# A change to a kernel

A Trainium2 kernel in Tile for eight cores. Each change is traced through the code before it is run; then its result is given, and at the end why.

## The inputs

From the reference program:

~~~python
kernel_name = 'mk_conv_preact_d2_conv_nhwc768_r2_1bedc6'
~~~

The reference program's inputs, by name, type and shape, before any split over the cores:

~~~text
x: bfloat16 [2, 48, 48, 384]
L0_conv_registers: bfloat16 [16, 384]
L0_conv_qkv_w: bfloat16 [1152, 384]
L0_conv_qkv_b: bfloat16 [1152]
L0_conv_out_w: bfloat16 [384, 384]
L0_conv_out_b: bfloat16 [384]
L1_conv_router_w: bfloat16 [4, 384]
L1_conv_router_b: bfloat16 [4]
L1_conv_fc1_w: bfloat16 [4, 96, 384]
L1_conv_fc1_b: bfloat16 [4, 96]
L1_conv_fc2_w: bfloat16 [4, 384, 96]
L1_conv_fc2_b: bfloat16 [4, 384]
~~~

## The kernel

This version passes the check below.

~~~python
import numpy as np
from concourse import mybir, bass
from concourse.libnrt import get_dma_mask_from_physical, PhysicalAddress, logical_to_physical_core_id
BF = mybir.dt.bfloat16
F32 = mybir.dt.float32
ACT = mybir.ActivationFunctionType
ALU = mybir.AluOpType
AX = mybir.AxisListType
POOL = mybir.EngineType.Pool
NPB = mybir.dt.np(BF)
NEG = -1.0e30
G = [list(range(8))]
SCALE = 1.0 / float(np.sqrt(np.float32(32.0)))
KS = [0, 7, 14, 21, 28, 35, 41]
SN = [126] * 5 + [108, 126]
HALF = [[(0, 0, 10), (1, 4, 17), (2, 11, 24), (3, 18, 24)],
        [(3, 24, 31), (4, 25, 38), (5, 32, 44), (6, 38, 48)]]
def input_shard_spec():
    return {"x": ("core_a", ("core_b", "hbm"), None, None)}
def _clip(v, lo, hi):
    return max(lo, min(hi, v))
def _consts():
    bfc = np.zeros((128, 606), np.float32)
    bfc[:, 0:128] = np.eye(128)
    for j in range(4):
        for kc in range(7):
            for kr in range(18):
                bfc[32 * j + kr, 128 + kc * 18 + kr] = 1
                bfc[32 * j + 18 + kc, 128 + kc * 18 + kr] = 1
    r = np.arange(128)
    bfc[0:96, 510:606] = np.eye(96)
    bfc[96, 510:606] = 1
    bfc[:, 254:382] = ((r[:, None] % 64) // 16 == r[None, :] // 32)
    bfc[:, 382:510] = (r[:, None] // 32 == np.arange(128)[None, :] % 64 // 16)
    fc = np.zeros((128, 144), np.float32)
    fc[:, 0:128] = (r[:, None] // 4 == r[None, :] // 4) / (2304.0 * 12)
    for a in range(4):
        fc[:, 128 + 4 * a:128 + 4 * a + a] = -1e-37
    mr = np.zeros((4, 128, 1008), np.float32)
    for p in range(4):
        A = np.full((18, 12), NEG)
        for q in range(12):
            s = _clip(12 * p + q - 3, 0, 41)
            for kr in range(18):
                if kr < 12:
                    R = 12 * p + kr
                elif kr < 15:
                    R = 12 * p + 12 + kr - 12 if p < 3 else -1
                else:
                    R = 12 * p - 3 + kr - 15 if p > 0 else -1
                if s <= R < s + 7:
                    A[kr, q] = 0
        col = 0
        for half in HALF:
            for t, a, b in half:
                for qc in range(a, b):
                    s = _clip(qc - 3, 0, 41)
                    for j in range(4):
                        mr[p, 32 * j:32 * j + 18, col:col + 12] = A
                        for i in range(7):
                            ok = s <= KS[t] + i < s + 7
                            mr[p, 32 * j + 18 + i, col:col + 12] = 0 if ok else NEG
                    col += 12
        assert col == 1008
    return bfc.astype(NPB), fc, mr.astype(NPB)
def _target(arm, r):
    node = arm.node_id_4
    ph = logical_to_physical_core_id(arm.logical - arm.logical % 8 + r, node)
    return ph, PhysicalAddress.from_phys(ph, node_id=node)
def kernel(tc, ins, outs):
    nc = tc.nc
    out = outs[0]
    xf = ins["x"][:].rearrange("b h w c -> (b h w) c")
    of = out[:].rearrange("b h w c -> (b h w) c")
    bfc_np, fc_np, mr_np = _consts()
    bfc_d = nc.inline_tensor(bfc_np, name="bfc_d")
    fc_d = nc.inline_tensor(fc_np, name="fc_d")
    mr_d = nc.inline_tensor(mr_np, name="mr_d")
    V, A, P, T, S = nc.vector, nc.scalar, nc.gpsimd, nc.tensor, nc.sync
    ET = mybir.EngineType
    with (
        tc.sbuf_pool(name="cst", bufs=1) as cst,
        tc.sbuf_pool(name="wk", bufs=1) as wk,
        tc.sbuf_pool(name="rot", bufs=2) as rot,
        tc.psum_pool(name="ps", bufs=2) as pp,
    ):
        def psS():
            return pp.tile([128, 2, 512], F32, name="pS", tag="s", bufs=2)
        def psM():
            return pp.tile([128, 512], F32, name="pM", tag="mm", bufs=2)
        def psO(tag):
            return pp.tile([128, 512], F32, name="p" + tag, tag=tag, bufs=1)
        def wide(p):
            return p[:].rearrange("p a b -> p (a b)").bitcast(BF)
        bfc = cst.tile([128, 606], BF, name="bfc")
        wn = cst.tile([128, 9, 384], BF, name="wn")
        xt = cst.tile([97, 6, 384], BF, name="xt")
        xh = cst.tile([96, 4, 384], BF, name="xh")
        brow = cst.tile([12, 128], BF, name="brow")
        rg = cst.tile([16, 384], BF, name="rg")
        fc = cst.tile([128, 144], F32, name="fc")
        mr = cst.tile([128, 1008], BF, name="mr")
        won = cst.tile([128, 3, 384], BF, name="won")
        f1n = cst.tile([128, 3, 384], BF, name="f1n")
        f2n = cst.tile([128, 3, 4, 96], BF, name="f2n")
        rw = cst.tile([4, 384], BF, name="rw")
        rb = cst.tile([1, 4], BF, name="rb")
        rb6 = cst.tile([1, 6, 4], BF, name="rb6")
        obp = cst.tile([128, 3], BF, name="obp")
        f2x = cst.tile([128, 384], BF, name="f2x")
        qw = ins["L0_conv_qkv_w"][:].rearrange("(t p) c -> p t c", p=128)
        S.dma_start(out=xt[0:96, :, :], in_=xf.rearrange("(i p) c -> p i c", p=96))
        A.preload_act_table_set("natural_log_exp_and_others")
        A.dma_start(out=bfc[:], in_=bfc_d[:])
        A.dma_start(out=wn[:, 0:2, :], in_=qw[:, 0:2, :])
        A.dma_start(out=wn[:, 2:4, :], in_=qw[:, 2:4, :])
        pid = S.partition_id()
        p4 = pid % 4
        P.dma_start(out=brow[0:9, :], in_=ins["L0_conv_qkv_b"][:].rearrange("(t p) -> t p", p=128))
        P.dma_start(out=rg[:], in_=ins["L0_conv_registers"][:])
        P.dma_start(out=fc[:], in_=fc_d[:])
        f2p = cst.tile([128, 3, 3, 128], BF, name="f2p")
        def perm_f2(ct):
            P.tensor_copy(f2p[:, ct].rearrange("p m (e r) -> p e m r", r=32), f2n[:, ct].rearrange("p e (m r) -> p e m r", r=32))
        ident = bfc[:, 0:128]
        maskL = bfc[:, 128:254]
        regm = bfc[:, 254:382]
        krm = bfc[:, 382:510]
        ident1 = bfc[0:97, 510:606]
        ones = cst.tile([128, 512], BF, name="ones")
        V.memset(ones[:], 1.0)
        half_ = cst.tile([128, 1], F32, name="mhalf")
        V.memset(half_[:], -0.5)
        def p3(ap, ct):
            return ap.rearrange("p (a t) -> p a t", t=3)[:, :, ct]
        xT = cst.tile([128, 3, 48, 18], BF, name="xT")
        bT = cst.tile([128, 9], F32, name="bT")
        b1 = cst.tile([128, 3], F32, name="b1")
        wT = cst.tile([128, 3, 1152], BF, name="wT")
        regT = cst.tile([128, 3, 16], BF, name="regT")
        woT = cst.tile([128, 3, 384], BF, name="woT")
        f1T = cst.tile([128, 3, 384], BF, name="f1T")
        f2T = cst.tile([128, 3, 384], BF, name="f2T")
        rwT = cst.tile([128, 3, 4], BF, name="rwT")
        kreg = cst.tile([128, 3, 128], BF, name="kreg")
        reg8 = cst.tile([128, 3, 8, 16], BF, name="reg8")
        vreg = cst.tile([128, 3, 128], BF, name="vreg")
        xn = cst.tile([128, 3, 48, 18], BF, name="xn")
        QT = cst.tile([128, 3, 576], BF, name="QT")
        KT = cst.tile([128, 3, 864], BF, name="KT")
        Vt = cst.tile([128, 7, 384], BF, name="Vt")
        OT = cst.tile([128, 3, 12, 48], BF, name="OT")
        x1 = cst.tile([128, 3, 12, 48], F32, name="x1")
        st1 = wk.tile([128, 3, 2], F32, name="st1")
        xsq = wk.tile([96, 6, 384], BF, name="xsq")
        st2 = wk.tile([128, 6, 2], F32, name="st2")
        racc = wk.tile([128, 288], F32, name="racc")
        P.memset(racc[:], 0.0)
        sqj = wk.tile([128, 288], BF, name="sqj")
        sqj2 = wk.tile([128, 288], BF, name="sqj2")
        b2 = wk.tile([128, 3], F32, name="b2")
        b2r = wk.tile([97, 384], BF, name="b2r")
        b2b = wk.tile([128, 3], BF, name="b2b")
        vb = wk.tile([128, 3], BF, name="vb")
        kcut = [0, 28, 48]
        ev1 = wk.tile([128, 8, 6], F32, name="ev1")
        halo = tc.collective(replica_groups=G, shared_outs=[xh[:], ev1[:]], sems=2)
        cc1 = halo.__enter__()
        for arm in tc.SwitchCoreId([POOL], n=256):
            me = arm.logical % 8
            my = int(arm) % 128
            nxt, prv = me // 4 * 4 + (me + 1) % 4, me // 4 * 4 + (me + 3) % 4
            tot = 0
            for to, j, k in ((nxt, 0, 4), (prv, 2, 0)):
                ph, pa = _target(arm, to)
                cc1.remote_dma(xh[:, j:j + 2], xt[0:96, k:k + 2], remote_sem=cc1.sems[0], pid=pa.pnc, routing_id=pa.rid, dma_engine_mask=get_dma_mask_from_physical(my, ph))
                tot += bin(get_dma_mask_from_physical(ph, my)).count("1")
            cc1.wait_inc(cc1.sems[0], tot, acquire=[xh[:]])
        order = tc.manual_schedule(engines={ET.PE, ET.DVE, ET.Activation, ET.Pool})
        def warm(n):
            pw = psO("o")
            for _ in range(n):
                T.matmul(pw[:], lhsT=ones[:, 0:128], rhs=ones[:], start=True, stop=True)
        def gn_send(st, tagn):
            n = 3 if tagn == "1" else 6
            ev = wk.tile([128, 8, 2 * n], F32, name="ev" + tagn)
            with tc.collective(replica_groups=G, shared_outs=[ev[:]], sems=1) as cc:
                (s,) = cc.sems
                inc = cc.remote_dma_broadcast_einops(ev[:], st[:].rearrange("p a b -> p (a b)"), remote_sem=s, repeat="R p f -> S p R f")
                cc.wait_inc(s, inc, acquire=[ev[:]])
            return ev
        def gn_finish(ev, tagn, gp):
            sm = wk.tile([128, 2], F32, name="sm" + tagn)
            V.tensor_reduce(sm[:], ev[:, bass.ds(b4, 4), :].rearrange("p r (c s) -> p s r c", s=2), axis=AX.XY, op=ALU.add)
            T.matmul(gp[:, 0:2], lhsT=fc[:, 0:128], rhs=sm[:], start=True, stop=True)
            sq = wk.tile([128, 1], F32, name="sq" + tagn)
            g2 = wk.tile([128, 1], F32, name="g2" + tagn)
            va = wk.tile([128, 1], F32, name="va" + tagn)
            rs = wk.tile([128, 1], F32, name="rs" + tagn)
            yield g2, rs
            if tagn == "1":
                V.tensor_scalar(g2[:], gp[:, 0:1], -1.0, None, op0=ALU.mult)
                V.tensor_tensor(sq[:], g2[:], g2[:], op=ALU.mult)
            else:
                A.activation(sq[:], gp[:, 0:1], ACT.Square)
            V.scalar_tensor_tensor(va[:], gp[:, 1:2], 1e-5, sq[:], op0=ALU.add, op1=ALU.subtract)
            if tagn != "1":
                V.tensor_scalar(g2[:], gp[:, 0:1], -1.0, None, op0=ALU.mult)
            P.tensor_tensor(rs[:], va[:], half_[:], op=ALU.pow)
            yield
        def wtrans(dst, src, eng):
            for ct in range(3):
                pm = psM()[:].bitcast(BF)
                for t in range(3):
                    T.transpose(pm[:, 128 * t:128 * t + 128], src(t, ct), ident)
                eng(dst[:, ct, :], pm[:, 0:384])
        with order:
            vp = V.partition_id()
            b4 = V.snap((vp // 4) * 4)
            def late_loads():
                P.tensor_copy(wn[0:1, 6:9, 0:1], st1[0:1, :, 0:1])
                S.dma_start(out=wn[:, 6:9, :], in_=qw[:, 6:9, :])
                for dst in (won[0:1, 0, 0:1], mr[0:1, 0:1], f1n[0:1, 0, 0:1]):
                    P.tensor_copy(dst, st1[0:1, 0, 0:1])
                P.tensor_copy(f2n[0:1, :, 0, 0:1], st1[0:1, :, 0:1])
                S.dma_start(out=mr[:], in_=mr_d[bass.ds(p4, 1), :, :].rearrange("o p c -> (o p) c"))
                S.dma_start(out=won[:], in_=ins["L0_conv_out_w"][:].rearrange("(t p) c -> p t c", p=128))
                S.dma_start(out=f1n[:], in_=ins["L1_conv_fc1_w"][:].rearrange("e h c -> (e h) c").rearrange("(t p) c -> p t c", p=128))
                for ct in range(3):
                    S.dma_start(out=f2n[:, ct], in_=ins["L1_conv_fc2_w"][:, 128 * ct:128 * ct + 128, :].rearrange("e p h -> p e h"))
                S.dma_start(out=obp[:], in_=ins["L0_conv_out_b"][:].rearrange("(p t) -> p t", t=3))
                S.dma_start(out=brow[9:12, :].rearrange("m (e r) -> m e r", r=32), in_=ins["L1_conv_fc1_b"][:].rearrange("e (m r) -> m e r", r=32))
                S.dma_start(out=rw[:], in_=ins["L1_conv_router_w"][:])
                P.memset(f2x[:], 0.0)
                S.dma_start(out=f2x[:].rearrange("(e r) c -> e r c", r=32)[:, 0, :], in_=ins["L1_conv_fc2_b"][:])
                S.dma_start(out=rb[:], in_=ins["L1_conv_router_b"][:].rearrange("(o e) -> o e", o=1))
            warm(6)
            V.tensor_copy(wn[0:1, 4:6, 0:1], xt[0:1, 0:2, 0:1])
            S.dma_start(out=wn[:, 4:6, :], in_=qw[:, 4:6, :])
            A.activation(xsq[:, 0:3], xt[0:96, 0:3], ACT.Square)
            V.tensor_tensor(xsq[:, 3:6], xt[0:96, 3:6], xt[0:96, 3:6], op=ALU.mult)
            sums = psO("d")
            for ct in range(3):
                for i in range(6):
                    T.matmul(sums[:, 2 * ct:2 * ct + 1], lhsT=p3(xt[0:96, i, :], ct), rhs=ones[0:96, 0:1], start=i == 0, stop=i == 5)
            warm(2)
            for ct in range(3):
                for i in (3, 4, 5, 0, 1, 2):
                    T.matmul(sums[:, 2 * ct + 1:2 * ct + 2], lhsT=p3(xsq[:, i, :], ct), rhs=ones[0:96, 0:1], start=i == 3, stop=i == 2)
            V.tensor_copy(st1[:].rearrange("p a b -> p (a b)"), sums[:, 0:6])
            cc1.remote_dma_broadcast_einops(ev1[:], st1[:].rearrange("p a b -> p (a b)"), remote_sem=cc1.sems[1], repeat="R p f -> S p R f")
            cc1.wait_inc(cc1.sems[1], 16, acquire=[ev1[:]])
            halo.__exit__(None, None, None)
            late_loads()
            px = [wide(psS()), wide(psS()), psO("o")[:].bitcast(BF)]
            for ct in range(3):
                for i in range(6):
                    T.transpose(px[ct][:, 96 * i:96 * i + 96], p3(xt[0:96, i, :], ct), ident[0:96, 0:96])
                (V.tensor_copy if ct == 1 else A.copy)(xT[:, ct, :, 0:12].rearrange("p k r -> p r k"), px[ct][:, 0:576].rearrange("p (r k) -> p r k", k=48))
            def wqk(ct, eng):
                pm = psM()[:].bitcast(BF)
                for t in range(4):
                    T.transpose(pm[:, 128 * t:128 * t + 128], p3(wn[:, t, :], ct), ident)
                eng(wT[:, ct, 0:512], pm[:, 0:512])
            def halo_t(ct, eng):
                for i, c0, q0, q1 in ((0, 672, 0, 96), (2, 576, 0, 96), (3, 672, 0, 48), (1, 768, 0, 96)):
                    T.transpose(px[ct][:, c0:c0 + q1 - q0], p3(xh[q0:q1, i, :], ct), ident[q0:q1, q0:q1])
                eng(xT[:, ct, :, 12:18].rearrange("p k r -> p r k"), px[ct][:, 576:864].rearrange("p (r k) -> p r k", k=48))
            wqk(0, V.tensor_copy)
            wqk(1, A.copy)
            halo_t(0, A.copy)
            gq = gn_finish(ev1, "1", sums[:, 16:18])
            g2, rs = next(gq)
            next(gq)
            halo_t(1, V.tensor_copy)
            halo_t(2, A.copy)
            wqk(2, V.tensor_copy)
            pm = psM()[:].bitcast(BF)
            T.transpose(pm[:, 0:9], brow[0:9, :], ident[0:9, 0:9])
            for c in range(3):
                T.transpose(pm[:, 16 + 16 * c:32 + 16 * c], p3(rg[:], c), ident[0:16, 0:16])
            V.tensor_copy(bT[:], pm[:, 0:9])
            A.copy(regT[:].rearrange("p a b -> p (a b)"), pm[:, 16:64])
            p45 = psM()[:].bitcast(BF)
            for c in range(3):
                for t in range(4, 6):
                    c0 = 256 * c + 128 * (t - 4)
                    T.transpose(p45[:, c0:c0 + 128], p3(wn[:, t, :], c), ident)
            A.copy(wT[:, :, 512:768], p45[:, 0:768].rearrange("p (c n) -> p c n", c=3))
            V.tensor_scalar(xn[:, :, 0:28, :], xT[:, :, 0:28, :], g2[:, 0:1], rs[:, 0:1], op0=ALU.add, op1=ALU.mult)
            P.tensor_scalar(xn[:, :, 28:48, :], xT[:, :, 28:48, :], g2[:, 0:1], rs[:, 0:1], op0=ALU.add, op1=ALU.mult)
            P.tensor_copy(reg8[:], regT[:].unsqueeze(2).to_broadcast([128, 3, 8, 16]))
            P.tensor_copy(vb[:], bT[:, 6:9])
            for ct in range(3):
                perm_f2(ct)
            P.tensor_copy(rb6[:], rb[:].unsqueeze(1).to_broadcast([1, 6, 4]))
            pk = psO("d")
            def reg_k():
                for g in range(3):
                    for ct in range(3):
                        T.matmul(pk[:, 16 * g:16 * g + 16], lhsT=wT[:, ct, 384 + 128 * g:512 + 128 * g], rhs=regT[:, ct, :], start=ct == 0, stop=ct == 2)
            def wv_t():
                px = wide(psS())
                for ct in range(3):
                    for t in range(6, 9):
                        c0 = 384 * ct + 128 * (t - 6)
                        T.transpose(px[:, c0:c0 + 128], p3(wn[:, t, :], ct), ident)
                A.copy(wT[:, :, 768:1152], px[:, 0:1152].rearrange("p (c n) -> p c n", c=3))
            def wo_t():
                for ct in range(3):
                    pm = psM()[:].bitcast(BF)
                    for t in range(3):
                        T.transpose(pm[:, 128 * t:128 * t + 128], won[:, t, 128 * ct:128 * ct + 128], ident)
                    V.tensor_copy(woT[:, ct, :], pm[:, 0:384])
            def kreg_evac():
                for g in range(3):
                    V.scalar_tensor_tensor(kreg[:, g, :].rearrange("p (a b) -> p a b", b=16), pk[:, 16 * g:16 * g + 16].unsqueeze(1).to_broadcast([128, 8, 16]), bT[:, 3 + g:4 + g], krm.rearrange("p (a b) -> p a b", b=16), op0=ALU.add, op1=ALU.mult)
            warm(2)
            def early_f():
                fo, fd = psO("o")[:].bitcast(BF), psO("d")[:].bitcast(BF)
                for ct in range(3):
                    for t in range(3):
                        c0 = 384 * (ct % 2) + 128 * t
                        T.transpose((fo if ct < 2 else fd)[:, c0:c0 + 128], p3(f1n[:, t, :], ct), ident)
                for t in range(3):
                    T.transpose(fd[:, 384 + 128 * t:512 + 128 * t], f2p[:, t, 0], ident)
                for ct in range(2):
                    A.copy(f1T[:, ct, :].rearrange("p (m e r) -> p m e r", e=4, r=32), fo[:, 384 * ct:384 * ct + 384].rearrange("p (e m r) -> p m e r", e=4, r=32))
                A.copy(f1T[:, 2, :].rearrange("p (m e r) -> p m e r", e=4, r=32), fd[:, 0:384].rearrange("p (e m r) -> p m e r", e=4, r=32))
                A.copy(f2T[:, 0, :], fd[:, 384:768])
            def late_regs():
                pm = psM()
                for ct in range(3):
                    T.matmul(pm[:, 0:384], lhsT=reg8[:, ct].rearrange("p a b -> p (a b)"), rhs=wT[:, ct, 768:1152], start=ct == 0, stop=ct == 2)
                V.tensor_tensor(vreg[:], pm[:, 0:384].rearrange("p (a b) -> p a b", b=128), regm.unsqueeze(1).to_broadcast([128, 3, 128]), op=ALU.mult)
            def late_f(which, ct):
                pm = psM()[:].bitcast(BF)
                for t in range(3):
                    T.transpose(pm[:, 128 * t:128 * t + 128], p3(f1n[:, t, :], ct) if which == 1 else f2p[:, t, ct], ident)
                if which == 1:
                    V.tensor_copy(f1T[:, ct, :].rearrange("p (m e r) -> p e m r", e=4, r=32), pm[:, 0:384].rearrange("p (e m r) -> p e m r", e=4, r=32))
                else:
                    V.tensor_copy(f2T[:, ct, :], pm[:, 0:384])
            units = [(g, h) for h in range(2) for g in range(3)]
            pts, prs = {}, {}
            def proj_qk(g, h):
                pm = psM()
                for ct in range(3):
                    T.matmul(pm[:, 0:288], lhsT=wT[:, ct, 128 * g:128 * g + 128], rhs=xn[:, ct, 24 * h:24 * h + 24, 0:12], start=ct == 0, stop=ct == 2)
                V.tensor_scalar(QT[:, g, 288 * h:288 * h + 288], pm[:, 0:288], bT[:, g:g + 1], None, op0=ALU.add)
                k0, k1 = kcut[h], kcut[h + 1]
                n = (k1 - k0) * 18
                pm = psM()
                for ct in range(3):
                    T.matmul(pm[:, 0:n], lhsT=wT[:, ct, 384 + 128 * g:512 + 128 * g], rhs=xn[:, ct, k0:k1, :], start=ct == 0, stop=ct == 2)
                V.tensor_scalar(KT[:, g, k0 * 18:k1 * 18], pm[:, 0:n], bT[:, 3 + g:4 + g], None, op0=ALU.add)
            def proj_v(t):
                n = SN[t]
                pm = psM()
                for ct in range(3):
                    T.matmul(pm[0:n, 0:384], lhsT=xn[:, ct].rearrange("p k r -> p (k r)")[:, 18 * KS[t]:18 * KS[t] + n], rhs=wT[:, ct, 768:1152], start=ct == 0, stop=ct == 2)
                V.tensor_copy(Vt[0:n, t, :], pm[0:n, 0:384])
            def scores(g, h, mid=None):
                pm = psO("d")
                T.matmul(pm[:, 0:288], lhsT=kreg[:, g, :], rhs=QT[:, g, 288 * h:288 * h + 288], start=True, stop=True)
                pr_ = rot.tile([128, 288], BF, name="preg", tag="preg", bufs=2)
                A.activation(pr_[:], pm[:, 0:288], ACT.Exp, scale=SCALE)
                prs[g, h] = pr_
                pair = [psS(), psS()]
                pts[g, h] = []
                for j in range(4):
                    q = slice(32 * j, 32 * j + 32)
                    T.matmul(pair[j // 2][0:126, j % 2, 0:504], lhsT=maskL[q, :], rhs=mr[q, 504 * h:504 * h + 504], start=True, stop=False, skip_group_check=True)
                col = 0
                for t, a, b in HALF[h]:
                    n = 12 * (b - a)
                    for j in range(4):
                        q = slice(32 * j, 32 * j + 32)
                        T.matmul(pair[j // 2][0:SN[t], j % 2, col:col + n], lhsT=KT[q, g, 18 * KS[t]:18 * KS[t] + SN[t]], rhs=QT[q, g, 12 * a:12 * b], start=False, stop=True, skip_group_check=True)
                    col += n
                for pr in range(2):
                    pt = rot.tile([128, 2, 504], BF, name="pt", tag="pt", bufs=5)
                    A.activation(pt[0:126], pair[pr][0:126, :, 0:504], ACT.Exp, scale=SCALE)
                    pts[g, h].append(pt)
                    if pr == 0 and mid is not None:
                        mid()
            def pv(g, h):
                o, d = psO("o"), psO("d")
                pt, prg = pts[g, h], prs[g, h]
                for dst, isd in ((d, True), (o, False)):
                    col = 0
                    for si, (t, a, b) in enumerate(HALF[h]):
                        n = 12 * (b - a)
                        q0 = 12 * (a - 24 * h)
                        for j in range(4):
                            q = slice(32 * j, 32 * j + 32)
                            hd = 32 * (4 * g + j)
                            lhs = ones[0:SN[t], 0:32] if isd else Vt[0:SN[t], t, hd:hd + 32]
                            T.matmul(dst[q, q0:q0 + n], lhsT=lhs, rhs=pt[j // 2][0:SN[t], j % 2, col:col + n], start=si == 0, stop=False, skip_group_check=True)
                        col += n
                T.matmul(d[:, 0:288], lhsT=regm[64:128, :], rhs=prg[64:128], start=False, stop=True, skip_group_check=True)
                T.matmul(o[:, 0:288], lhsT=vreg[0:64, g, :], rhs=prg[0:64], start=False, stop=True, skip_group_check=True)
                return o, d
            def norm(g, h, od):
                o, d = od
                ld = rot.tile([128, 288], F32, name="ld", tag="ld", bufs=2)
                A.activation(ld[:], d[:, 0:288], ACT.Ln)
                rc = rot.tile([128, 288], F32, name="rc", tag="rc", bufs=2)
                A.activation(rc[:], ld[:], ACT.Exp, scale=-1.0)
                P.tensor_tensor(racc[:], racc[:], rc[:], op=ALU.add)
                V.tensor_tensor(OT[:, g, :, 24 * h:24 * h + 24].rearrange("p r k -> p k r"), o[:, 0:288].rearrange("p (k r) -> p k r", r=12), rc[:].rearrange("p (k r) -> p k r", r=12), op=ALU.mult)
            po_banks = {}
            def out_close(h, cts):
                for ct in cts:
                    pm = po_banks[h][ct]
                    V.tensor_scalar(x1[:, ct, :, 24 * h:24 * h + 24], pm.rearrange("p (r k) -> p r k", k=24), b2[:, ct:ct + 1], None, op0=ALU.add, op1=ALU.add, accum_out=sth[:, h, ct:ct + 1])
                    A.activation(sqj[:], pm, ACT.Square, bias=b2[:, ct:ct + 1], accum_out=sqh[:, h, ct:ct + 1])
            proj_qk(0, 0)
            reg_k()
            kreg_evac()
            wv_t()
            scores(0, 0)
            proj_qk(1, 0)
            proj_v(0)
            proj_v(1)
            scores(1, 0)
            proj_v(2)
            proj_v(3)
            late_regs()
            proj_qk(2, 0)
            od = pv(0, 0)
            late_f(2, 1)
            norm(0, 0, od)
            scores(2, 0)
            early_f()
            proj_qk(0, 1)
            proj_v(4)
            od = pv(1, 0)
            late_f(2, 2)
            norm(1, 0, od)
            scores(0, 1)
            wo_t()
            proj_qk(1, 1)
            proj_v(5)
            od = pv(2, 0)
            proj_v(6)
            pm = psM()
            for ct in range(3):
                for g in range(3):
                    T.matmul(pm[:, ct:ct + 1], lhsT=p3(woT[:, g, :], ct), rhs=vb[:, g:g + 1], start=g == 0, stop=g == 2)
            V.tensor_tensor(b2[:], pm[:, 0:3], obp[:], op=ALU.add)
            V.tensor_copy(b2b[:], b2[:])
            norm(2, 0, od)
            scores(1, 1)
            proj_qk(2, 1)
            od = pv(0, 1)
            pm = psM()
            for ct in range(3):
                T.matmul(pm[96:97, 128 * ct:128 * ct + 128], lhsT=b2b[:, ct:ct + 1], rhs=ident, start=True, stop=True, tile_position=(0, 96))
            V.tensor_copy(b2r[96:97, :].rearrange("p (a t) -> p t a", t=3), pm[96:97, 0:384].rearrange("p (t a) -> p t a", t=3))
            P.tensor_copy(xt[96:97, 0:6, :], b2r[96:97, :].unsqueeze(1).to_broadcast([1, 6, 384]))
            for ct in range(3):
                pm = psM()
                po_banks[0] = {ct: pm[:, 0:288]}
                for g in range(3):
                    T.matmul(pm[:, 0:288], lhsT=p3(woT[:, g, :], ct), rhs=OT[:, g, :, 0:24], start=g == 0, stop=g == 2)
                xr = x1[:, ct, :, 0:24]
                V.scalar_tensor_tensor(xr, pm[:, 0:288].rearrange("p (r k) -> p r k", k=24), b2[:, ct:ct + 1], xT[:, ct, 0:24, 0:12].rearrange("p k r -> p r k"), op0=ALU.add, op1=ALU.add, accum_out=st2[:, ct, 0:1])
            norm(0, 1, od)
            scores(2, 1, mid=lambda: norm(1, 1, pv(1, 1)))
            for ct in range(3):
                V.scalar_tensor_tensor(sqj[:].rearrange("p (r k) -> p r k", k=24), x1[:, ct, :, 0:24], 1.0, x1[:, ct, :, 0:24], op0=ALU.mult, op1=ALU.mult, accum_out=st2[:, ct, 1:2])
            bank = {}
            def po(i):
                return bank[i][0:96, 0:384]
            def pre_a(i):
                T.matmul(po(i), lhsT=ident1, rhs=xt[:, i, :], start=True, stop=False)
            def pre_b(i, gs):
                for g in gs:
                    T.matmul(po(i), lhsT=OT[:, g].rearrange("p r k -> p (r k)")[:, 96 * i:96 * i + 96], rhs=woT[:, g, :], start=False, stop=False)
            def out_x(ct):
                T.matmul(pb[ct], lhsT=ident, rhs=xT[:, ct, 24:48, 0:12].rearrange("p k r -> p r k"), start=True, stop=False)
            def out_g(ct, gs):
                for g in gs:
                    T.matmul(pb[ct], lhsT=p3(woT[:, g, :], ct), rhs=OT[:, g, :, 24:48], start=False, stop=g == 2)
            pb = [psM()[:, 0:288], psM()[:, 0:288], None]
            w1 = psS()
            bank[0], bank[1] = w1[:, 0], w1[:, 1]
            for ct in (0, 1):
                out_x(ct)
                out_g(ct, [0])
            for i in (0, 1):
                pre_a(i)
                pre_b(i, [0])
            for ct in (0, 1):
                out_g(ct, [1])
            od = pv(2, 1)
            norm(2, 1, od)
            w2 = psS()
            pb[2] = w2[:, 0, 0:288]
            bank[2], bank[3] = w2[:, 1], w2[:, 0]
            out_x(2)
            out_g(2, [0, 1])
            for i in (0, 1):
                pre_b(i, [1])
            pre_a(2)
            pre_b(2, [0, 1])
            for ct in range(3):
                out_g(ct, [2])
            def x1_evac(ct):
                V.tensor_scalar(x1[:, ct, :, 24:48], pb[ct].rearrange("p (r k) -> p r k", k=24), b2[:, ct:ct + 1], None, op0=ALU.add, op1=ALU.add, accum_out=st2[:, 3 + ct, 0:1])
            def x1_sq(ct):
                A.activation(sqj2[:], pb[ct], ACT.Square, bias=b2[:, ct:ct + 1], accum_out=st2[:, 3 + ct, 1:2])
            x1_evac(0)
            x1_sq(1)
            A.activation(x1[:, 1, :, 24:48], pb[1].rearrange("p (r k) -> p r k", k=24), ACT.Identity, bias=b2[:, 1:2], accum_out=st2[:, 4, 0:1])
            x1_sq(0)
            x1_evac(2)
            V.scalar_tensor_tensor(sqj[:].rearrange("p (r k) -> p r k", k=24), x1[:, 2, :, 24:48], 1.0, x1[:, 2, :, 24:48], op0=ALU.mult, op1=ALU.mult, accum_out=st2[:, 5, 1:2])
            A.preload_act_table_set("gelu_and_others")
            ev2 = gn_send(st2, "2")
            for i in (0, 1, 2):
                pre_b(i, [2])
            pm = psM()[:].bitcast(BF)
            for ct in range(3):
                T.transpose(pm[:, 4 * ct:4 * ct + 4], p3(rw[:], ct), ident[0:4, 0:4])
            T.transpose(pm[:, 16:28], brow[0:12, :], ident[0:12, 0:12])
            V.tensor_copy(rwT[:].rearrange("p a b -> p (a b)"), pm[:, 0:12])
            V.tensor_copy(b1[:], pm[:, 25:28])
            bank[4] = psO("o")
            for i in (4,):
                pre_a(i)
                pre_b(i, [0, 1, 2])
            lg = psO("d")
            def warmd(n):
                for _ in range(n):
                    T.matmul(lg[:, 0:512], lhsT=ones[:, 0:128], rhs=ones[:], start=True, stop=True, skip_group_check=True)
            warmd(2)
            gq = gn_finish(ev2, "2", psM())
            g22, rs2 = next(gq)
            next(gq)
            pre_a(3)
            pre_b(3, [0, 1, 2])
            warmd(2)
            T.matmul(lg[0:96, 0:24], lhsT=ones[0:1, 0:96], rhs=rb6[:].rearrange("p a b -> p (a b)"), start=True, stop=False, skip_group_check=True)
            xn2 = cst.tile([128, 3, 576], BF, name="xn2")
            x1f = x1[:].rearrange("p c r k -> p c (r k)")
            nb = wk.tile([128, 1], F32, name="nb")
            P.tensor_tensor(nb[:], g22[:], rs2[:], op=ALU.mult)
            for k in range(2):
                cs = slice(192 * k, 192 * k + 192)
                V.tensor_scalar(xn2[:, :, cs], x1f[:, :, cs], g22[:, 0:1], rs2[:, 0:1], op0=ALU.add, op1=ALU.mult)
            A.activation(xn2[:, :, 384:576], x1f[:, :, 384:576], ACT.Identity, bias=nb[:], scale=rs2[:])
            for i in range(6):
                for ct in range(3):
                    T.matmul(lg[0:96, 4 * i:4 * i + 4], lhsT=xn2[:, ct, 96 * i:96 * i + 96], rhs=rwT[:, ct, :], start=False, stop=ct == 2, skip_group_check=True)
            l3 = lg[0:96, 0:24].rearrange("p (a b) -> p a b", b=4)
            B44 = [96, 6, 4, 4]
            mx = wk.tile([96, 6], F32, name="mx")
            V.tensor_reduce(mx[:], l3, axis=AX.X, op=ALU.max)
            l3s = wk.tile([96, 6, 4], F32, name="l3s")
            V.tensor_copy(l3s[:], l3)
            Ls = wk.tile([96, 6, 4], F32, name="Ls")
            V.tensor_tensor(Ls[:], l3, mx[:].unsqueeze(2).to_broadcast([96, 6, 4]), op=ALU.subtract)
            df = wk.tile(B44, F32, name="df")
            V.tensor_tensor(df[:], l3s[:].unsqueeze(2).to_broadcast(B44), l3s[:].unsqueeze(3).to_broadcast(B44), op=ALU.subtract)
            th = wk.tile([96, 6, 4], F32, name="th")
            A.activation(th[:], Ls[:], ACT.Tanh, scale=0.5)
            gt = wk.tile(B44, F32, name="gt")
            V.tensor_tensor(gt[:], df[:], fc[0:96, 128:144].rearrange("p (a b) -> p a b", b=4).unsqueeze(1).to_broadcast(B44), op=ALU.is_gt)
            rk = wk.tile([96, 6, 4], F32, name="rk")
            V.tensor_reduce(rk[:], gt[:], axis=AX.X, op=ALU.add)
            om = wk.tile([96, 6, 4], F32, name="om")
            V.tensor_scalar(om[:], th[:], -1.0, 1.0, op0=ALU.mult, op1=ALU.add)
            sp = wk.tile([96, 6, 4], F32, name="sp")
            V.tensor_scalar(sp[:], rk[:], 1.5, 1e-8, op0=ALU.is_lt, op1=ALU.add)
            orc = wk.tile([96, 6, 4], F32, name="orc")
            V.reciprocal(orc[:], om[:])
            E = wk.tile([96, 6, 4], F32, name="E")
            V.scalar_tensor_tensor(E[:], th[:], 1.0, orc[:], op0=ALU.add, op1=ALU.mult)
            ep = wk.tile([96, 6, 4], F32, name="ep")
            V.tensor_tensor(ep[:], sp[:], E[:], op=ALU.mult)
            es = wk.tile([96, 6, 4], F32, name="es")
            V.scalar_tensor_tensor(es[:], rk[:], 1.5, E[:], op0=ALU.is_lt, op1=ALU.mult)
            den = wk.tile([96, 6], F32, name="den")
            V.tensor_reduce(den[:], ep[:], axis=AX.X, op=ALU.add)
            rden = wk.tile([96, 6], F32, name="rden")
            V.reciprocal(rden[:], den[:])
            cbw = wk.tile([96, 6, 4, 32], BF, name="cbw")
            hid = cst.tile([128, 3, 576], BF, name="hid")
            hw = cst.tile([128, 3, 576], BF, name="hw")
            ws = cst.tile([128, 576], BF, name="ws")
            def fc1(k, ms):
                cs = slice(288 * k, 288 * k + 288)
                for m in ms:
                    pm = psM()
                    for ct in range(3):
                        T.matmul(pm[:, 0:288], lhsT=f1T[:, ct, 128 * m:128 * m + 128], rhs=xn2[:, ct, cs], start=ct == 0, stop=ct == 2)
                    A.activation(hid[:, m, cs], pm[:, 0:288], ACT.Gelu, bias=b1[:, m:m + 1])
            CH = [(i, i + 1) for i in range(6)]
            NCH = len(CH)
            recv = [wk.tile([96, 8, b - a, 384], BF, name=f"recv{k}") for k, (a, b) in enumerate(CH)]
            def wexp(i0, i1):
                if i1 == i0 + 1:
                    V.tensor_scalar(cbw[:, i0], es[:, i0, :].unsqueeze(2).to_broadcast([96, 4, 32]), rden[:, i0:i1], None, op0=ALU.mult)
                else:
                    sh = [96, i1 - i0, 4, 32]
                    V.tensor_tensor(cbw[:, i0:i1], es[:, i0:i1, :].unsqueeze(3).to_broadcast(sh), rden[:, i0:i1].unsqueeze(2).unsqueeze(3).to_broadcast(sh), op=ALU.mult)
            wps = {}
            def wmm(i0, i1):
                pm = psM()
                for i in range(i0, i1):
                    wps[i] = pm[:, 96 * (i - i0):96 * (i - i0) + 96]
                    T.matmul(wps[i], lhsT=cbw[:, i].rearrange("p e r -> p (e r)"), rhs=ident[0:96, 0:96], start=True, stop=True)
                return pm[:, 0:96 * (i1 - i0)]
            def mulp(i):
                cs = slice(96 * i, 96 * i + 96)
                V.tensor_tensor(hw[:, :, cs], hid[:, :, cs], wps[i].unsqueeze(1).to_broadcast([128, 3, 96]), op=ALU.mult)
            def mul(i0, i1):
                cs = slice(96 * i0, 96 * i1)
                V.tensor_tensor(hw[:, :, cs], hid[:, :, cs], ws[:, cs].unsqueeze(1).to_broadcast([128, 3, 96 * (i1 - i0)]), op=ALU.mult)
            def fin(i):
                ts = slice(96 * i, 96 * i + 96)
                for m in range(3):
                    T.matmul(po(i), lhsT=hw[:, m, ts], rhs=f2T[:, m, :], start=False, stop=False)
                T.matmul(po(i), lhsT=ws[:, ts], rhs=f2x[:], start=False, stop=True)
            def evac(i, eng):
                for k, (a, b) in enumerate(CH):
                    if a <= i < b:
                        eng(recv[k][:, 0, i - a, :], po(i))
            fc1(0, [0, 1])
            warmd(2)
            fc1(0, [2])
            warmd(1)
            fc1(1, [0])
            warmd(1)
            fc1(1, [1])
            wexp(0, 1)
            w = wmm(0, 1)
            bank[5] = psO("d")
            pre_a(5)
            pre_b(5, [0, 1, 2])
            wexp(1, 3)
            mulp(0)
            A.copy(ws[:, 0:96], w)
            w = wmm(1, 3)
            V.tensor_copy(ws[:, 96:288], w)
            fin(0)
            evac(0, A.copy)
            mul(1, 3)
            fc1(1, [2])
            wexp(3, 6)
            fin(1)
            evac(1, A.copy)
            w = wmm(3, 6)
            V.tensor_copy(ws[:, 288:576], w)
            fin(2)
            mul(3, 4)
            evac(2, A.copy)
            fin(3)
            mul(4, 6)
            evac(3, V.tensor_copy)
            fin(4)
            evac(4, A.copy)
            fin(5)
            evac(5, V.tensor_copy)
        with tc.collective(replica_groups=G, shared_outs=[r[:, 1:8] for r in recv], sems=NCH) as cc:
            for arm in tc.SwitchCoreId([POOL], n=256):
                me = arm.logical % 8
                my = int(arm) % 128
                if me:
                    ph, pa = _target(arm, 0)
                    mask = get_dma_mask_from_physical(my, ph)
                    for k in range(NCH):
                        cc.remote_dma(recv[k][:, me], recv[k][:, 0], remote_sem=cc.sems[k], pid=pa.pnc, routing_id=pa.rid, dma_engine_mask=mask)
                else:
                    cc.wait_entry_barrier(synchronizes=[])
                    tot = sum(bin(get_dma_mask_from_physical(_target(arm, r)[0], my)).count("1") for r in range(1, 8))
                    for k in range(NCH):
                        cc.wait_inc(cc.sems[k], tot, acquire=[recv[k][:, 1:8]])
        gp_ = nc.partition_id()
        with tc.If(gp_ == 0):
            for k, (a, b) in enumerate(CH):
                for own in ([0, 1] if k == 0 else []):
                    S.dma_start(out=of[96 * own:96 * own + 96, :], in_=recv[own][:, 0, 0])
                for u in range(b - a):
                    def dst(r0, r1):
                        return of.rearrange("(r i p) c -> i p r c", i=6, p=96)[a + u, :, r0:r1, :]
                    S.dma_start(out=dst(1 if k < 2 else 0, 8), in_=recv[k][:, 1 if k < 2 else 0:, u])
~~~

## The check

Each version is built for the chip and then run in the instruction-level simulator with its race detector on. The run must end, and the outputs must be finite and agree with the reference within bounds. A version can fail by a data race, a semaphore race, a deadlock, NaN or inf, wrong values, a read of memory that it has not written, or a refusal by the build. The simulator fills memory that was never written with NaN and refuses most reads of bytes that still belong to an earlier tile. Tile gives a tile its slot at its first write; tiles of one tag take their slots in the order in which the code first writes them, while other ready work may be reordered; a deadlock over slots is found when the kernel is built.

## Change 1, to the kernel above

~~~diff
--- before.py
+++ after.py
@@ -37,6 +37,7 @@
     for a in range(4):
         fc[:, 128 + 4 * a:128 + 4 * a + a] = -1e-37
     mr = np.zeros((4, 128, 1008), np.float32)
+    m01 = np.zeros((4, 126, 1008), np.float32)
     for p in range(4):
         A = np.full((18, 12), NEG)
         for q in range(12):
@@ -60,9 +61,11 @@
                         for i in range(7):
                             ok = s <= KS[t] + i < s + 7
                             mr[p, 32 * j + 18 + i, col:col + 12] = 0 if ok else NEG
+                            if ok:
+                                m01[p, 18 * i:18 * i + 18, col:col + 12] = A == 0
                     col += 12
         assert col == 1008
-    return bfc.astype(NPB), fc, mr.astype(NPB)
+    return bfc.astype(NPB), fc, np.ascontiguousarray(mr[:, :, 504:]).astype(NPB), m01.astype(NPB)
 def _target(arm, r):
     node = arm.node_id_4
     ph = logical_to_physical_core_id(arm.logical - arm.logical % 8 + r, node)
@@ -72,9 +75,10 @@
     out = outs[0]
     xf = ins["x"][:].rearrange("b h w c -> (b h w) c")
     of = out[:].rearrange("b h w c -> (b h w) c")
-    bfc_np, fc_np, mr_np = _consts()
+    bfc_np, fc_np, mr_np, m01_np = _consts()
     bfc_d = nc.inline_tensor(bfc_np, name="bfc_d")
     fc_d = nc.inline_tensor(fc_np, name="fc_d")
+    m01_d = nc.inline_tensor(m01_np, name="m01_d")
     mr_d = nc.inline_tensor(mr_np, name="mr_d")
     V, A, P, T, S = nc.vector, nc.scalar, nc.gpsimd, nc.tensor, nc.sync
     ET = mybir.EngineType
@@ -99,7 +103,8 @@
         brow = cst.tile([12, 128], BF, name="brow")
         rg = cst.tile([16, 384], BF, name="rg")
         fc = cst.tile([128, 144], F32, name="fc")
-        mr = cst.tile([128, 1008], BF, name="mr")
+        mr = cst.tile([128, 504], BF, name="mr")
+        m01 = cst.tile([126, 1008], BF, name="m01")
         won = cst.tile([128, 3, 384], BF, name="won")
         f1n = cst.tile([128, 3, 384], BF, name="f1n")
         f2n = cst.tile([128, 3, 4, 96], BF, name="f2n")
@@ -220,14 +225,15 @@
             def late_loads():
                 P.tensor_copy(wn[0:1, 6:9, 0:1], st1[0:1, :, 0:1])
                 S.dma_start(out=wn[:, 6:9, :], in_=qw[:, 6:9, :])
-                for dst in (won[0:1, 0, 0:1], mr[0:1, 0:1], f1n[0:1, 0, 0:1]):
+                for dst in (m01[0:1, 0:1], won[0:1, 0, 0:1], mr[0:1, 0:1], f1n[0:1, 0, 0:1]):
                     P.tensor_copy(dst, st1[0:1, 0, 0:1])
                 P.tensor_copy(f2n[0:1, :, 0, 0:1], st1[0:1, :, 0:1])
-                S.dma_start(out=mr[:], in_=mr_d[bass.ds(p4, 1), :, :].rearrange("o p c -> (o p) c"))
+                S.dma_start(out=m01[:], in_=m01_d[bass.ds(p4, 1), :, :].rearrange("o p c -> (o p) c"))
                 S.dma_start(out=won[:], in_=ins["L0_conv_out_w"][:].rearrange("(t p) c -> p t c", p=128))
                 S.dma_start(out=f1n[:], in_=ins["L1_conv_fc1_w"][:].rearrange("e h c -> (e h) c").rearrange("(t p) c -> p t c", p=128))
                 for ct in range(3):
                     S.dma_start(out=f2n[:, ct], in_=ins["L1_conv_fc2_w"][:, 128 * ct:128 * ct + 128, :].rearrange("e p h -> p e h"))
+                S.dma_start(out=mr[:], in_=mr_d[bass.ds(p4, 1), :, :].rearrange("o p c -> (o p) c"))
                 S.dma_start(out=obp[:], in_=ins["L0_conv_out_b"][:].rearrange("(p t) -> p t", t=3))
                 S.dma_start(out=brow[9:12, :].rearrange("m (e r) -> m e r", r=32), in_=ins["L1_conv_fc1_b"][:].rearrange("e (m r) -> m e r", r=32))
                 S.dma_start(out=rw[:], in_=ins["L1_conv_router_w"][:])
@@ -300,12 +306,11 @@
                     for ct in range(3):
                         T.matmul(pk[:, 16 * g:16 * g + 16], lhsT=wT[:, ct, 384 + 128 * g:512 + 128 * g], rhs=regT[:, ct, :], start=ct == 0, stop=ct == 2)
             def wv_t():
-                px = wide(psS())
                 for ct in range(3):
-                    for t in range(6, 9):
-                        c0 = 384 * ct + 128 * (t - 6)
-                        T.transpose(px[:, c0:c0 + 128], p3(wn[:, t, :], ct), ident)
-                A.copy(wT[:, :, 768:1152], px[:, 0:1152].rearrange("p (c n) -> p c n", c=3))
+                    pm = psM()[:].bitcast(BF)
+                    for t in range(3):
+                        T.transpose(pm[:, 128 * t:128 * t + 128], p3(wn[:, 6 + t, :], ct), ident)
+                    V.tensor_copy(wT[:, ct, 768:1152], pm[:, 0:384])
             def wo_t():
                 for ct in range(3):
                     pm = psM()[:].bitcast(BF)
@@ -317,17 +322,13 @@
                     V.scalar_tensor_tensor(kreg[:, g, :].rearrange("p (a b) -> p a b", b=16), pk[:, 16 * g:16 * g + 16].unsqueeze(1).to_broadcast([128, 8, 16]), bT[:, 3 + g:4 + g], krm.rearrange("p (a b) -> p a b", b=16), op0=ALU.add, op1=ALU.mult)
             warm(2)
             def early_f():
-                fo, fd = psO("o")[:].bitcast(BF), psO("d")[:].bitcast(BF)
-                for ct in range(3):
+                fo = psO("o")[:].bitcast(BF)
+                for ct in range(2):
                     for t in range(3):
-                        c0 = 384 * (ct % 2) + 128 * t
-                        T.transpose((fo if ct < 2 else fd)[:, c0:c0 + 128], p3(f1n[:, t, :], ct), ident)
-                for t in range(3):
-                    T.transpose(fd[:, 384 + 128 * t:512 + 128 * t], f2p[:, t, 0], ident)
+                        c0 = 384 * ct + 128 * t
+                        T.transpose(fo[:, c0:c0 + 128], p3(f1n[:, t, :], ct), ident)
                 for ct in range(2):
                     A.copy(f1T[:, ct, :].rearrange("p (m e r) -> p m e r", e=4, r=32), fo[:, 384 * ct:384 * ct + 384].rearrange("p (e m r) -> p m e r", e=4, r=32))
-                A.copy(f1T[:, 2, :].rearrange("p (m e r) -> p m e r", e=4, r=32), fd[:, 0:384].rearrange("p (e m r) -> p m e r", e=4, r=32))
-                A.copy(f2T[:, 0, :], fd[:, 384:768])
             def late_regs():
                 pm = psM()
                 for ct in range(3):
@@ -343,7 +344,7 @@
                     V.tensor_copy(f2T[:, ct, :], pm[:, 0:384])
             units = [(g, h) for h in range(2) for g in range(3)]
             pts, prs = {}, {}
-            def proj_qk(g, h):
+            def proj_qk(g, h, kact=False):
                 pm = psM()
                 for ct in range(3):
                     T.matmul(pm[:, 0:288], lhsT=wT[:, ct, 128 * g:128 * g + 128], rhs=xn[:, ct, 24 * h:24 * h + 24, 0:12], start=ct == 0, stop=ct == 2)
@@ -353,7 +354,10 @@
                 pm = psM()
                 for ct in range(3):
                     T.matmul(pm[:, 0:n], lhsT=wT[:, ct, 384 + 128 * g:512 + 128 * g], rhs=xn[:, ct, k0:k1, :], start=ct == 0, stop=ct == 2)
-                V.tensor_scalar(KT[:, g, k0 * 18:k1 * 18], pm[:, 0:n], bT[:, 3 + g:4 + g], None, op0=ALU.add)
+                if kact:
+                    A.activation(KT[:, g, k0 * 18:k1 * 18], pm[:, 0:n], ACT.Identity, bias=bT[:, 3 + g:4 + g])
+                else:
+                    V.tensor_scalar(KT[:, g, k0 * 18:k1 * 18], pm[:, 0:n], bT[:, 3 + g:4 + g], None, op0=ALU.add)
             def proj_v(t):
                 n = SN[t]
                 pm = psM()
@@ -368,22 +372,29 @@
                 prs[g, h] = pr_
                 pair = [psS(), psS()]
                 pts[g, h] = []
-                for j in range(4):
-                    q = slice(32 * j, 32 * j + 32)
-                    T.matmul(pair[j // 2][0:126, j % 2, 0:504], lhsT=maskL[q, :], rhs=mr[q, 504 * h:504 * h + 504], start=True, stop=False, skip_group_check=True)
+                if mid is not None:
+                    for j in range(4):
+                        q = slice(32 * j, 32 * j + 32)
+                        T.matmul(pair[j // 2][0:126, j % 2, 0:504], lhsT=maskL[q, :], rhs=mr[q, :], start=True, stop=False, skip_group_check=True)
                 col = 0
                 for t, a, b in HALF[h]:
                     n = 12 * (b - a)
                     for j in range(4):
                         q = slice(32 * j, 32 * j + 32)
-                        T.matmul(pair[j // 2][0:SN[t], j % 2, col:col + n], lhsT=KT[q, g, 18 * KS[t]:18 * KS[t] + SN[t]], rhs=QT[q, g, 12 * a:12 * b], start=False, stop=True, skip_group_check=True)
+                        T.matmul(pair[j // 2][0:126, j % 2, col:col + n], lhsT=KT[q, g, 18 * KS[t]:18 * KS[t] + 126], rhs=QT[q, g, 12 * a:12 * b], start=mid is None, stop=True, skip_group_check=True)
                     col += n
                 for pr in range(2):
-                    pt = rot.tile([128, 2, 504], BF, name="pt", tag="pt", bufs=5)
+                    pt = rot.tile([128, 2, 504], BF, name="pt", tag="pt", bufs=6)
                     A.activation(pt[0:126], pair[pr][0:126, :, 0:504], ACT.Exp, scale=SCALE)
                     pts[g, h].append(pt)
-                    if pr == 0 and mid is not None:
-                        mid()
+                    if pr == 0:
+                        if mid is not None:
+                            mid()
+                        else:
+                            maskmul(P, g, h, 0)
+            def maskmul(eng, g, h, pr):
+                pt = pts[g, h][pr]
+                eng.tensor_tensor(pt[0:126], pt[0:126], m01[:, 504 * h:504 * h + 504].unsqueeze(1).to_broadcast([126, 2, 504]), op=ALU.mult)
             def pv(g, h):
                 o, d = psO("o"), psO("d")
                 pt, prg = pts[g, h], prs[g, h]
@@ -415,35 +426,41 @@
                     pm = po_banks[h][ct]
                     V.tensor_scalar(x1[:, ct, :, 24 * h:24 * h + 24], pm.rearrange("p (r k) -> p r k", k=24), b2[:, ct:ct + 1], None, op0=ALU.add, op1=ALU.add, accum_out=sth[:, h, ct:ct + 1])
                     A.activation(sqj[:], pm, ACT.Square, bias=b2[:, ct:ct + 1], accum_out=sqh[:, h, ct:ct + 1])
-            proj_qk(0, 0)
+            proj_qk(0, 0, kact=True)
             reg_k()
             kreg_evac()
             wv_t()
             scores(0, 0)
             proj_qk(1, 0)
             proj_v(0)
+            early_f()
             proj_v(1)
+            maskmul(V, 0, 0, 1)
             scores(1, 0)
+            proj_qk(2, 0)
             proj_v(2)
             proj_v(3)
+            maskmul(V, 1, 0, 1)
             late_regs()
-            proj_qk(2, 0)
             od = pv(0, 0)
-            late_f(2, 1)
+            late_f(1, 2)
             norm(0, 0, od)
             scores(2, 0)
-            early_f()
             proj_qk(0, 1)
             proj_v(4)
+            maskmul(V, 2, 0, 1)
             od = pv(1, 0)
-            late_f(2, 2)
+            late_f(2, 0)
             norm(1, 0, od)
             scores(0, 1)
             wo_t()
             proj_qk(1, 1)
             proj_v(5)
+            maskmul(V, 0, 1, 1)
             od = pv(2, 0)
             proj_v(6)
+            late_f(2, 1)
+            late_f(2, 2)
             pm = psM()
             for ct in range(3):
                 for g in range(3):
@@ -453,6 +470,7 @@
             norm(2, 0, od)
             scores(1, 1)
             proj_qk(2, 1)
+            maskmul(V, 1, 1, 1)
             od = pv(0, 1)
             pm = psM()
             for ct in range(3):
~~~

### Trace

**Step 1. The hunks.**
- `_consts` builds `m01` (4, 126, 1008) and returns `mr[:, :, 504:]`. The kernel unpacks four values and adds `m01_d`.
- Tile `mr` shrinks to [128, 504]. New tile `m01` is [126, 1008] BF.
- `late_loads` adds an `m01` anchor and load, and moves the `mr` load after `f2n`.
- `wv_t` moves from one `psS` tile to three `psM` tiles, evacuated by DVE.
- `early_f` keeps only f1T[0:2] in tag `o`.
- `proj_qk` gains `kact`.
- `scores` drops the mask matmul unless `mid` is given and uses 126 rows throughout. Tag `pt` goes to 6 bufs. New `maskmul`.
- The call order changes: `early_f`, `proj_qk(2, 0)`, `late_f(...)` and the `maskmul(V, ...)` calls.

**Step 2. Mask table.** HALF[0] has widths 10+13+13+6 = 42, and HALF[1] has 7+13+12+10 = 42, so each half is 504 columns. The slice `504:` of `mr` is half 1. Its only reader is `rhs=mr[q, :]` under `mid is not None`, and `mid` is passed only in `scores(2, 1, ...)`, so the half matches. For `m01`, rows `18 * i + kr` are key column i, key row kr. KT columns come from `xn[:, ct, k0:k1, :]`, that is 18*k + r, so PSUM row 18*i + kr is the same key. `A == 0` is (18, 12) and fills an 18x12 block. Non-ok blocks stay 0. Columns follow the HALF order in both table and scores.

**Step 3. Loads.** `m01_d[bass.ds(p4, 1)]` gives [126, 1008], the tile's shape; `mr_d` gives [128, 504]. The anchors write one element on Pool, and the DMAs overwrite it, ordered by Tile's tracking. Both loads precede the first maskmul and the `mr` matmul in program order. The later `mr` load is read only by `scores(2, 1)`.

**Step 4. Scores without the mask matmul.** With `start=mid is None`, four matmuls per bank each carry start. j = 0..3 go to `pair[j // 2][..., j % 2]`, which is four different 2 KiB banks, so different row tiles never share a bank. Does the second start in one bank destroy the first columns? The Trainium skill's PSUM page says first_mm clears bits over the bank and not data, and nothing accumulates here. Columns 0:120, 120:276, 276:432, 432:504 are disjoint and cover all 504 in half 0; half 1 gives 84, 156, 144, 120, also 504. The exp read of `[0:126, :, 0:504]` is therefore fully written.

**Step 5. The 126 rows for t=5.** SN[5] is 108, and the slice is now KT 630:756, inside 864. `proj_qk(g, 1)` wrote 504:864, so those bytes are written. In half 0 the largest is t=3, 378:504, exactly the `kcut` end 28*18 = 504. t=6 is 738:864. Does the extra key 41 get counted twice? `pv` still takes `0:SN[t]` rows, so rows 108:126 of t=5 are dropped.

**Step 6. Unmasked exponentials.** Edge cores receive wrapped halo rows, since `nxt, prv` wrap within four cores, so every xT byte is real data, normalised like the rest. The exponent is an ordinary scaled score. It stays finite, and multiplication by 0 gives 0. `pv` sums denominators from the masked `pt`, so both sums agree with the old result.

**Step 7. Is every tile masked before use?** Part 0 is masked on Pool inside `scores`, after `pts[g, h].append(pt)`. `maskmul` is defined after `scores` but before its first call. Part 1:
- (0,0) and (1,0) precede `pv(0, 0)`.
- (2,0) precedes `pv(1, 0)`.
- (0,1) precedes `pv(2, 0)`.
- (1,1) precedes `pv(0, 1)`, and `pv(1, 1)` comes later in `mid`.
- (2,1) has the additive mask on both parts.

Five units are masked once per part.

**Step 8. Operand legality of maskmul.** All three operands are bf16 in SBUF at partition 0, so Pool touches no PSUM and DVE's two inputs share a quadrant. The broadcast is [126, 2, 504], three dims. Pool cores work on their own partitions, and inputs come from ACT and DMA, for which Tile emits waits.

**Step 9. Slots of `pt` and `preg`.** With six slots, tile 7 (`scores(0, 1)`) reuses tile 1, last read by `pv(0, 0)`, earlier in program order. Tile 9 reuses 3 (`pv(1, 0)`). Tile 11 reuses 5 (`pv(2, 0)`), and 12 reuses 6. `preg` 3 reuses 1 after `pv(0, 0)`. No first write waits on a later reader under the manual order.

**Step 10. PSUM tags.** `s`: `px[0]`, `px[1]` end in `halo_t`; then pairs, each read by its own exps before the next pair. `d`: sums, `pk` (ended by `kreg_evac`), scores(0,0), scores(1,0), `pv(0, 0)`, and its reader `norm(0, 0, od)` precedes scores(2,0). `o`: `px[2]`, warm, then `early_f`'s `fo`, read by two A copies before `pv(0, 0)`. Between each `pv` and its `norm` only `psM` tiles appear (`late_f`, `proj_v`, the b2 sum, and for `od = pv(0, 1)` the b2b and x1 work), so held banks are not requested again. `psM` tiles are each evacuated by the call that fills them, within two slots; `wv_t` evacuates its 384 bf16 columns inside the loop.

**Step 11. Transposed weights.** `wv_t` puts t=6..8 at `768 + 128 * t`, as before. f1T[0:2] come from `early_f`, f1T[2] from `late_f(1, 2)`, and f2T[0], [1], [2] from `late_f(2, ...)`. The which == 1 branch was not called before. It writes `(m e r) -> p e m r` from `(e m r) -> p e m r`, the same permutation as the A copy with loops exchanged: four dims, 384 elements both sides. `early_f` uses fo columns 0:768 of 1024, and f1n is loaded by then. `f2p` is written by `perm_f2` before.

**Step 12. `kact`.** Identity with an fp32 [128, 1] bias, PSUM in and bf16 SBUF out, is the operation DVE did; the skill says identity sits in every table set. `bT` is written earlier.

**Step 13. Dependencies and space.** Pool waits on f2n and rb before its first maskmul; those DMAs wait on st1 anchors and the `f2x` memset, all earlier on Pool, so no cycle forms. `proj_qk(2, 0)` moved earlier writes columns of QT and KT with g=2 that nobody reads before scores(2,0). SBUF grows by about 3 KiB per partition (m01 2016, pt 2016, mr minus 1008), with a rough total well under the limit.

**Step 14. Weighing.** No failing access was found. The riskiest new access is the unmasked scores with repeated start in a bank and the wider t=5 read. Disjoint `col:col + n` ranges and `proj_qk(g, 1)` writing KT 504:864 close it. The forecast is that the version passes.

Verdict before the run: it passes the check (chance of passing: 88 in 100).

### Result

The version passed the check.

## Why change 1 passed

A near version read memory that it had not written, or went out of bounds:

~~~text
concourse.bass_interp.WorkerFailure: Worker process crashed during simulation: 1 (exit code 1), 2 (exit code 1), 3 (exit code 1), 4 (exit code 1), 5 (exit code 1), 6 (exit code 1), 7 (exit code 1), 8 (exit code 1)
Worker 1 raised RuntimeError: Attempt to read data for psum tensor pS_1401 (id: 48) accessed memory that's potentially conflicting with
- pS_1311 (line 92, id: 39)
(The other workers' errors are in this exception's `raised`, and on stderr.)
~~~

From that version to this one:

~~~diff
--- before.py
+++ after.py
@@ -382,5 +382,5 @@
                     for j in range(4):
                         q = slice(32 * j, 32 * j + 32)
-                        T.matmul(pair[j // 2][0:SN[t], j % 2, col:col + n], lhsT=KT[q, g, 18 * KS[t]:18 * KS[t] + SN[t]], rhs=QT[q, g, 12 * a:12 * b], start=mid is None, stop=True, skip_group_check=True)
+                        T.matmul(pair[j // 2][0:126, j % 2, col:col + n], lhsT=KT[q, g, 18 * KS[t]:18 * KS[t] + 126], rhs=QT[q, g, 12 * a:12 * b], start=mid is None, stop=True, skip_group_check=True)
                     col += n
                 for pr in range(2):
~~~

The easiest place to break is the exp read `pair[pr][0:126, :, 0:504]`. In the passing kernel the mask matmul wrote `[0:126, ..., 0:504]` with `start=True`, so every byte was fresh even where a score block was shorter. The change keeps that matmul only when `mid is not None`.

For the other units the score matmuls alone must fill the read. Six key blocks have 126 rows, but `SN` gives block 5 only 108. In half 1 the block widths are 84, 156, 144 and 120, so block 5 covers columns 240:384. The near version wrote `0:SN[t]`, which left rows 108:126 of those columns untouched in each bank.

Its message reports a read of `pS_1401` that may conflict with `pS_1311`, likely an earlier tile in the same slot of tag `s`. The first unit that meets this is likely `scores(0, 1)`, as half 0 uses no block 5. The rule, from the stated check and the message, is that most reads of bytes still belonging to an earlier tile are refused, this exp read among them.

The line `pair[j // 2][0:126, j % 2, col:col + n]` closes it. Its operand is KT 630:756, inside 864 and written by `proj_qk(g, 1)` (504:864). The extra rows are key 41; `pv` drops them through `0:SN[t]`, so block 6 counts that key once.

On a chip. No chip run of this version is shown, and a pass in the simulator leaves that open.

The trace in hindsight. The forecast was right. Steps 4 and 5 decided it: disjoint column ranges that add up to 504, and block 5 widened to 126 rows with written KT columns. Step 14 named that access as the riskiest.

Step 10 is false in "each evacuated by the call that fills them". `wmm` returns an unread tile that `mulp`, `A.copy` or `V.tensor_copy` reads later, and `pb[0]` and `pb[1]` are filled by `out_x` and `out_g` but read later, `pb[0]` by `x1_evac` and `x1_sq`, `pb[1]` by `x1_sq` and an `A.activation`. Those lines are unchanged, and the conclusion holds. Step 11's `768 + 128 * t` is false for t=6..8, where it would leave the 1152 columns of `wT`; it fits the loop's own t of 0 to 2, so blocks 6 to 8 land at 768, 896 and 1024, as before.

The result settles for the simulator the doubts about repeated starts in one bank, the unmasked exponentials, the six `pt` slots and the reordered calls. The space total in step 13 was only estimated; the build accepted it.

To carry over. When a full-tile PSUM initialisation such as a mask matmul is removed, check that the remaining matmuls write every row and column of the later read, above all where one block is shorter than the rest.
